# A change to a kernel

A Trainium2 kernel in raw Bass. Each change is traced through the code before it is run; then its result is given, and at the end why.

## The inputs

From the reference program:

~~~python
kernel_name = 'mk_flamingo_gated_d4_seqx_r8_47ca67'
~~~

The reference program's inputs, by name, type and shape:

~~~text
x: float32 [64, 64, 256]
ctx_2048: float32 [64, 64, 256]
_lenS2: int32 [64]
g_xattn: float32 [4]
g_ffn: float32 [4]
L0_ffn_router_weight: float32 [16, 256]
L0_ffn_router_bias: float32 [16]
L0_ffn_gate_up_proj: float32 [16, 256, 512]
L0_ffn_gate_up_proj_bias: float32 [16, 512]
L0_ffn_down_proj: float32 [16, 256, 256]
L0_ffn_down_proj_bias: float32 [16, 256]
L1_ffn_w_gate_up: float32 [1408, 256]
L1_ffn_w_down: float32 [256, 704]
L1_ffn_norm_weight: float32 [256]
L2_xattn_context_lens: int32 [1]
L2_xattn_Wq: float32 [256, 256]
L2_xattn_bq: float32 [256]
L2_xattn_gq: float32 [256]
L2_xattn_Wk: float32 [256, 256]
L2_xattn_bk: float32 [256]
L2_xattn_gk: float32 [256]
L2_xattn_Wv: float32 [256, 256]
L2_xattn_bv: float32 [256]
L2_xattn_Wk_img: float32 [256, 256]
L2_xattn_bk_img: float32 [256]
L2_xattn_gk_img: float32 [256]
L2_xattn_Wv_img: float32 [256, 256]
L2_xattn_bv_img: float32 [256]
L2_xattn_Wo: float32 [256, 256]
L2_xattn_bo: float32 [256]
L2_ffn_w_router: float32 [256, 128]
L2_ffn_w_gate: float32 [256, 1024]
L2_ffn_w_up: float32 [256, 1024]
L2_ffn_w_down: float32 [128, 256]
L2_ffn_amplitudes: float32 [128, 8, 2]
L2_ffn_expert_scale: float32 [128]
L2_ffn_shared_w_gate: float32 [256, 256]
L2_ffn_shared_w_up: float32 [256, 256]
L2_ffn_shared_w_down: float32 [256, 256]
L3_xattn_w_q: float32 [256, 256]
L3_xattn_b_q: float32 [256]
L3_xattn_w_k: float32 [256, 256]
L3_xattn_b_k: float32 [256]
L3_xattn_w_v: float32 [256, 256]
L3_xattn_b_v: float32 [256]
L3_xattn_w_k_img: float32 [256, 256]
L3_xattn_b_k_img: float32 [256]
L3_xattn_w_v_img: float32 [256, 256]
L3_xattn_b_v_img: float32 [256]
L3_xattn_w_o: float32 [256, 256]
L3_xattn_b_o: float32 [256]
L3_xattn_g_q: float32 [256]
L3_xattn_g_k: float32 [256]
L3_xattn_g_k_img: float32 [256]
L3_ffn_Wg: float32 [256, 8]
L3_ffn_w1: float32 [8, 256, 1024]
L3_ffn_w2: float32 [8, 1024, 256]
~~~

## The kernel

This version passes the check below. Parts that the changes do not touch are left out, as marked.

~~~python
from contextlib import ExitStack
import concourse.bass as bass
from concourse import mybir
F32 = mybir.dt.float32
BF16 = mybir.dt.bfloat16
U32 = mybir.dt.uint32
I32 = mybir.dt.int32
ALU = mybir.AluOpType
ACT = mybir.ActivationFunctionType
AX_X = mybir.AxisListType.X
P = 128
BATCH, SEQ, DIM = 64, 64, 256
TILES = BATCH * SEQ // P
KC = DIM // P
# ... lines 15 to 47 left out
    def __init__(self, eng, sem, step=0, per=0, base=0):
        self.eng, self.sem, self.step, self.per, self.base, self.n = eng, sem, step, per, base, 0
# ... lines 50 to 57 left out
        self.nc, self.ctx, self.sems, self.used = nc, ctx, ExitStack(), []
# ... lines 59 to 68 left out
        self.half = sb(ctx, "half", [P, 64], F32)
    def sb(self, ctx, name, shape, dt, side=None):
        return ctx.enter_context(self.nc.sbuf_tensor(name, shape, dt, side=side))
    def ps(self, ctx, name, shape, dt=F32):
        return ctx.enter_context(self.nc.psum_tensor(name, shape, dt))
    def sem(self, name):
        handle = self.sems.enter_context(self.nc.semaphore(name))
        self.used.append(handle.num)
        return handle
# ... lines 78 to 90 left out
def phase_front(core, x, ctx_tiles, g_xattn, g_ffn, ctxT_dram, q_pieces, k_pieces, n_pieces, pairs, slots):
# ... lines 92 to 99 left out
    gates_loaded, w_loaded, made, tanhed, ones_set = (core.sem("fr_" + k) for k in ("gl", "wl", "mk", "th", "on"))
# ... lines 101 to 109 left out
    with ExitStack() as ctx:
# ... lines 111 to 129 left out
        psS = core.ps(ctx, "fr_psS", [P, 512])
# ... lines 131 to 137 left out
        with nc.Block() as block:
# ... lines 139 to 188 left out
            def _(pool):
# ... lines 190 to 193 left out
                pool.memset(core.half[:, :], -0.5).then_inc(made, 1)
# ... lines 195 to 208 left out
                for g in range(NG):
# ... lines 210 to 214 left out
                    pool.tensor_tensor(core.rstd[:, group(g)], vareps[:, group(g)], core.half[:, 0:G], ALU.pow).then_inc(powed, 1)
# ... lines 216 to 259 left out
            def _(act):
# ... lines 261 to 270 left out
                for g in range(NG):
# ... lines 272 to 288 left out
                    act.activation(nrm[:, :, :, :], psS[:, 0:KC * G * H].rearrange("p (k g h) -> p k g h", k=KC, g=G), ACT.Sqrt).then_inc(rooted, 1)
# ... lines 290 to 378 left out
def phase_norms(core, name):
    nc = core.nc
    stats_done, aggr_done, powed = core.sem(name + "_stats"), core.sem(name + "_aggr"), core.sem(name + "_pow")
    with ExitStack() as ctx:
        stats = core.sb(ctx, name + "_st", [P, TILES, 6], F32)
        vareps = core.sb(ctx, name + "_ve", [P, TILES], F32)
        with nc.Block() as block:
# ... lines 386 to 395 left out
            def _(pool):
                pool.wait_ge(aggr_done, TILES + 1)
                pool.tensor_tensor(core.rstd[:, :], vareps[:, :], core.half[:, 0:TILES], ALU.pow).then_inc(powed, 1)
                pool.wait_ge(powed, 1)
def phase_project(core, name, E, result, weight_rows=None, weight_cols=None, bias=None, yT_all=None, squares=None, prefetch=None):
# ... lines 401 to 497 left out
def phase_topk(core, name, E, K, lg_all, score_all, gate, kind, capacity=None):
    nc = core.nc
    T = TILES
    chain, found, exped, posed, ioted = (core.sem(name + n) for n in ("_ch", "_fd", "_ex", "_ps", "_io"))
    with ExitStack() as ctx:
# ... lines 503 to 513 left out
        if capacity is not None:
            mask = core.sb(ctx, name + "_mask", [P, T, E], F32)
# ... lines 516 to 520 left out
        with nc.Block() as block:
# ... lines 522 to 539 left out
            def _(pe):
                if capacity is not None:
                    pe.wait_ge(posed, 1)
                    pe.wait_ge(ioted, 4)
                    pe.matmul(psR[:, 0:T * E], before[:, :], mask[:, :, :], start=True, stop=True).then_inc(found, 1)
                    pe.matmul(psC[:, 0:T * E], ones[:, :], mask[:, :, :], start=True, stop=True).then_inc(found, 1)
# ... lines 546 to 610 left out
def phase_split(core, name, src, pieces, l2norm):
# ... lines 612 to 619 left out
    made = core.sem(name + "_mk")
    n_store = PIECES
    with ExitStack() as ctx:
# ... lines 623 to 625 left out
        if l2norm:
# ... lines 627 to 631 left out
            psS = core.ps(ctx, name + "_psS", [P, 512])
            psT = core.ps(ctx, name + "_psT", [P, 512])
            psN = core.ps(ctx, name + "_psN", [P, G, DIM])
        with nc.Block() as block:
# ... lines 636 to 688 left out
            def _(act):
# ... lines 690 to 696 left out
                for i in range(-1, NG):
# ... lines 698 to 703 left out
                    if front:
                        act.wait_ge(summed, i + 2)
                        act.activation(nrm[:, :, :, :], psS[:, 0:KC * G * H].rearrange("p (k g h) -> p k g h", k=KC, g=G), ACT.Sqrt).then_inc(rooted, 1)
# ... lines 707 to 783 left out
    def __init__(self, core, ctx, name, q_pieces, k_pieces, early, held_first=2):
        self.core, self.name, self.early, self.held_first = core, name, early, held_first
# ... lines 786 to 789 left out
    def hold(self, ctx, part, slots, side=None):
# ... lines 791 to 794 left out
        tensor, at = self.held[operand][m]
# ... lines 796 to 807 left out
def phase_attend(core, name, slots, ctxT_dram, gate, scale, with_max, beside=None, prelude=None):
# ... lines 809 to 816 left out
    S_BANKS = 3 if with_max else 6
# ... lines 818 to 820 left out
    s_done = [core.sem(f"{n}_sd{b}") for b in range(2)]
# ... lines 822 to 825 left out
    exp_done, pv_done, out_done, gathered, v_laid, made, cleared, gated, inverted, scaled, added, ones_set = (
        core.sem(n + k) for k in ("_ex", "_pv", "_ov", "_ga", "_la", "_mk", "_cl", "_gt", "_iv", "_sc", "_ad", "_on"))
    with ExitStack() as ctx:
# ... lines 829 to 839 left out
        psS = core.ps(ctx, n + "_psS", [P, S_BANKS, 512])
# ... lines 841 to 844 left out
        def at_tile(operand, partitions, t, h, columns=slice(0, DIM)):
# ... lines 846 to 861 left out
        with nc.Block() as block:
# ... lines 863 to 905 left out
            def _(sp):
# ... lines 907 to 930 left out
                for t in range(TILES):
# ... lines 932 to 934 left out
                    if s < NS:
# ... lines 936 to 939 left out
                        elif with_max and t % 2:
# ... lines 941 to 947 left out
            def _(pe):
                def scores(t, h):
                    k = item(t, h)
                    if h == 0 and t % SLOT_TILES == 0:
                        s = t // SLOT_TILES
                        pe.wait_ge(qk_loaded[s % BUFS], 16 * LOADS * (s // BUFS + 1))
                    if k >= 2:
                        pe.wait_ge(ring_read, k - 1)
                    for f in range(2):
                        for b in range(2):
                            ins = pe.matmul(psM[:, k % 2, b, f * DIM:(f + 1) * DIM], at_tile("q", rows(b, ROWS), t, h, slice(f * P, (f + 1) * P)),
                                            at_tile("k", rows(b, ROWS), t, h), start=True, stop=True, tile_position=(HALF * b, 0))
                            if f == 1:
                                ins.then_inc(s_done[b], 1)
                def scores_t(t, h):
                    if h == 0:
                        if with_max:
                            pe.wait_ge(shift_loaded[t % 2], 64 * (t // 2 + 1))
                        elif t % SLOT_TILES == 0:
# ... lines 967 to 971 left out
                    for k in range(KC):
                        for b in range(2):
                            ins = pe.matmul(psS[:, (first + b) % S_BANKS, k * DIM:(k + 1) * DIM], at_tile("k", rows(b, KR), t, h, slice(k * P, (k + 1) * P)),
                                            at_tile("q", rows(b, KR), t, h), start=True, stop=True, tile_position=(HALF * b, 0))
                            if k == KC - 1:
                                ins.then_inc(st_done[b], 1)
                def values(t, part):
                    b, g, k = part // 4, part // 2 % 2, part % 2
                    if part == 0:
# ... lines 981 to 984 left out
                    for q in range(4):
                        ins = pe.matmul(psV[32 * q:32 * q + 2 * V, b, :], vt[:, t % 4, 2 * k + b, g, q, :], pt[:, probs(t, 4 * g + q), b, k, :],
                                        start=(g == 0 and k == 0), stop=(g == 1 and k == KC - 1), tile_position=(0, 32 * q))
# ... lines 988 to 993 left out
                def gather(t, out):
                    pe.wait_ge(out_done, t + 1)
                    for d in range(2):
                        for b in range(2):
                            ins = pe.matmul(out[HALF * b:HALF * b + HALF, d * DIM:(d + 1) * DIM], pick[:, d, :, :, :].rearrange("p g q d -> p (g q d)"),
                                            ov[:, t % 2, b, :], start=True, stop=True, tile_position=(0, HALF * b))
# ... lines 1000 to 1008 left out
                if with_max:
                    for h in range(HEADS):
                        scores(0, h)
                    scores(1, 0)
                    scores(1, 1)
                    turn_and_gather(-1)
                    for h in range(2, HEADS):
                        scores(1, h)
                for t in range(TILES):
                    for h in range(HEADS):
# ... lines 1019 to 1023 left out
                        if t and with_max:
                            for part in ((), (0,), (1,), (2,), (3,), (4,), (5,), (6, 7))[h]:
                                values(t - 1, part)
# ... lines 1027 to 1029 left out
                        if with_max:
                            if t + LEAD < TILES:
                                scores(t + LEAD, h)
                            if h == 1:
                                turn_and_gather(t)
                        elif t and h == 7:
# ... lines 1036 to 1038 left out
                for part in range(HEADS):
                    values(TILES - 1, part)
# ... lines 1041 to 1047 left out
            def _(act):
# ... lines 1049 to 1059 left out
                for t in range(TILES):
                    for h in range(HEADS):
                        if with_max:
                            for b in range(2):
                                act.wait_ge(st_done[b], HEADS * t + h + 1)
                                probs_free(t, h, b)
                                act.activation(pt[:, probs(t, h), b, :, :], psS[:, unit(t, h, b) % S_BANKS, :].rearrange("p (k c) -> p k c", k=KC),
                                               ACT.Exp, scale=scale).then_inc(exp_done, 1)
                        else:
# ... lines 1069 to 1072 left out
                            act.activation(pt[:, probs(t, h), :, :, :], psS[:, first:first + 2, :].rearrange("p b (k c) -> p b k c", k=KC),
# ... lines 1074 to 1079 left out
            def _(dve):
                def maxima(t, h):
                    k = item(t, h)
                    for b in range(2):
                        dve.wait_ge(s_done[b], HEADS * t + h + 1)
# ... lines 1085 to 1147 left out
def phase_turn_weights(core, name, pairs):
# ... lines 1149 to 1151 left out
    with ExitStack() as ctx:
        w = core.sb(ctx, name + "_w", [P, n, KC, DIM], F32)
        wt = core.sb(ctx, name + "_wt", [P, n, KC, DIM], F32)
        ps = core.ps(ctx, name + "_ps", [P, n, 512])
        with nc.Block() as block:
# ... lines 1157 to 1173 left out
            def _(act):
                for m in range(n):
                    act.wait_ge(turned, m + 1)
# ... lines 1177 to 1183 stand in the diff
    KBD = KC * 2 * CJ * SEQ
    VBD = 2 * (CH // 2) * 2 * CV
    def __init__(self, core, ctx, name, room_a, room_b, ctxT_dram, weights, kbd_dram, vbd_dram):
        n = self.name = name
        self.core, self.ctxT, self.weights = core, ctxT_dram, weights
        self.kbd_dram, self.vbd_dram = kbd_dram, vbd_dram
        self.w = room_a[:, 0:4, :].rearrange("p (l k) o -> p l k o", l=2)
        self.b = room_a[:, 4:6, :]
# ... lines 1192 to 1198 stand in the diff
        self.vbd = flat[:, 0:2 * self.VBD].rearrange("p (u c) -> p u c", u=2)
        self.query_gain = flat[:, 3584:4096].rearrange("p (l o) -> p l o", l=2)
        self.gained = core.sem(n + "_gn")
        self.square = flat[:, 3072:3072 + self.ITEMS]
        self.base = flat[:, 3200:3200 + self.ITEMS]
        self.rms = flat[:, 3328:3328 + self.ITEMS]
        self.mask = flat[:, 3456:3456 + CJ]
        self.psK = core.ps(ctx, n + "_psK", [P, 2, 512])
        self.psT = core.ps(ctx, n + "_psT", [P, 2, 512])
        self.made, self.w_loaded, self.projected, self.biased, self.squared, self.based, self.powed = (
            core.sem(n + k) for k in ("_mk", "_wl", "_pj", "_bi", "_sq", "_bs", "_pw"))
# ... lines 1210 to 1227 left out
    def sync(self, sp):
        def store_keys(i):
            u = i % 2
            sp.wait_ge(self.keys_laid, i + 1)
            sp.dma_start(self.kbd_dram[i // TILES][i % TILES], self.kbd[:, u, :]).then_inc(self.k_stored[u], 16)
# ... lines 1233 to 1245 left out
    def gpsimd_setup(self, pool):
        pool.memset(self.vbd, 0.0).then_inc(self.made, 1)
        pool.memset(self.mask, 1.0).then_inc(self.made, 1)
        pool.wait_ge(self.made, 2)
        for u in range(2):
# ... lines 1251 to 1266 stand in the diff
            pool.tensor_tensor(self.rms[:, i:i + 1], self.base[:, i:i + 1], self.core.half[:, 0:1], ALU.pow).then_inc(self.powed, 1)
    def tensor(self, pe):
        def project(i):
            layer, u = i // TILES, i % 2
            pe.wait_ge(self.loaded[i % 4], 16 * (i // 4 + 1))
            if i >= 2:
                pe.wait_ge(self.biased, i - 1)
            for k in range(KC):
                ins = pe.matmul(self.psK[:, u, :], self.ct[:, i % 4, k, :], self.w[:, layer, k, :], start=(k == 0), stop=(k == KC - 1))
            ins.then_inc(self.projected, 1)
# ... lines 1277 to 1285 left out
        for i in range(0, self.ITEMS, 2):
            project(i)
            project(i + 1)
# ... lines 1289 to 1293 left out
    def scalar(self, act):
        def square(i):
            act.wait_ge(self.biased, i + 1)
# ... lines 1297 to 1303 stand in the diff
                square(i)
                square(i + 1)
            if i >= 2:
                act.wait_ge(self.v_stored[u], 16 * (i // 2))
            for b in range(2):
                for hh in range(2):
                    src = self.kv[SEQ * b:SEQ * b + SEQ, i % 4, DIM:2 * DIM].rearrange("p (a h w) -> p a h w", h=2, w=CW)[:, :, hh, :]
                    dst = self.vbd[SEQ * hh:SEQ * hh + SEQ, u, :].rearrange("p (b a h w) -> p b a h w", b=2, h=2, w=CV)
                    ins = act.activation(dst[:, b, :, hh, 0:CW], src, ACT.Copy)
            ins.then_inc(self.values_laid, 1)
# ... lines 1314 to 1320 stand in the diff
        dve.wait_ge(self.projected, i + 1)
        if i >= 4:
            dve.wait_ge(self.values_laid, i - 3)
# ... lines 1324 to 1331 left out
    def lay(self, dve, i):
# ... lines 1333 to 1336 left out
        src = self.psT[:, u, 0:DIM].rearrange("p (x a c) -> p x a c", a=1, c=SEQ).broadcast_to([P, 2 * KC, CJ, SEQ])
        mask = self.mask.rearrange("p (a j b) -> p a j b", a=1, b=1).broadcast_to([P, 2 * KC, CJ, SEQ])
        dve.tensor_tensor(self.kbd[:, u, :].rearrange("p (x j c) -> p x j c", j=CJ, c=SEQ), src, mask, ALU.mult).then_inc(self.keys_laid, 1)
# ... lines 1340 to 1359 left out
def phase_cross(core, name, kbd_dram, vbd_dram, wq, bq, wo, bo, gate, prefetch=None):
    nc = core.nc
    n = name + "_"
    XC = DIM // 2
    NK = 4
    w_loaded, bias_scaled, bias_added = (core.sem(n + k) for k in ("wl", "bs", "ba"))
# ... lines 1366 to 1372 stand in the diff
    k_loaded = [core.sem(f"{n}kl{m}") for m in range(NK)]
    v_loaded = [core.sem(f"{n}vl{m}") for m in range(NK)]
    with ExitStack() as ctx:
        sb, ps = core.sb, core.ps
# ... lines 1377 to 1381 left out
        kbd = sb(ctx, n + "kbd", [P, NK, KC, 2, CJ * SEQ], F32)
        vbd = sb(ctx, n + "vbd", [P, NK, 2, CH // 2, 2 * CV], F32)
# ... lines 1384 to 1386 left out
        base = sb(ctx, n + "base", [P, TILES], F32)
# ... lines 1388 to 1392 left out
        qT = sb(ctx, n + "qT", [P, 3, KC, P], F32)
        prob = sb(ctx, n + "prob", [P, 2, CH, SEQ], F32)
        pT = sb(ctx, n + "pT", [P, 2, CH // 2, P], F32)
        mx = sb(ctx, n + "mx_sb", [P, CH], F32)
        rden = sb(ctx, n + "rden", [P, CH], F32)
        o = sb(ctx, n + "o", [P, 2, DIM], F32)
# ... lines 1399 to 1405 stand in the diff
        heads = psO[:, 0:CH * CV].rearrange("p (h w) -> p h w", w=CV)
        def ok(t):
            return 0 <= t < TILES
        with nc.Block() as block:
            @block.sync
            def _(sp):
# ... lines 1412 to 1416 left out
                def load_values(t):
                    if t >= NK:
                        sp.wait_ge(pv_done, t - NK + 1)
# ... lines 1420 to 1427 stand in the diff
                    if t == 8 and prefetch is not None:
                        prefetch(sp)
                load_values(TILES - 2)
                load_values(TILES - 1)
            @block.gpsimd
            def _(pool):
                pool.memset(ones[:, :], 1.0).then_inc(ones_made, 1)
                for s in range(-6, TILES + 1):
                    t = s + 6
                    if ok(t):
# ... lines 1438 to 1440 left out
                        pool.tensor_tensor(core.rstd[:, t:t + 1], vareps[:, t:t + 1], core.half[:, 0:1], ALU.pow).then_inc(rooted, 1)
# ... lines 1442 to 1448 left out
                    if ok(t):
                        pool.wait_ge(sum_copied, t + 1)
                        pool.tensor_scalar(base[:, t:t + 1], square[:, t:t + 1], CW / DIM, CW * 1e-6, ALU.mult, ALU.add).then_inc(q_based, 1)
                        pool.wait_ge(q_based, t + 1)
                        pool.tensor_tensor(rms[:, t:t + 1], base[:, t:t + 1], core.half[:, 0:1], ALU.pow).then_inc(q_rooted, 1)
# ... lines 1454 to 1460 left out
            def _(pe):
# ... lines 1462 to 1471 left out
                def project(t):
                    u = t % 2
                    if t == 0:
                        pe.wait_ge(w_loaded, 16 * 5)
                    pe.wait_ge(y_copied, t + 1)
                    if t:
                        pe.wait_ge(q_ready, t)
                    if t >= 7:
                        pe.wait_ge(added, t - 6)
                    for c in range(KC):
                        for k in range(KC):
                            ins = pe.matmul(psQ[:, 0, c * P:(c + 1) * P], wqs[:, k, c * P:(c + 1) * P], yT[:, u, k, :], start=(k == 0), stop=(k == KC - 1))
                    ins.then_inc(q_done, 1)
                def sum_squares(t):
# ... lines 1486 to 1488 left out
                    pe.wait_ge(q_added, t + 1)
                    pe.wait_ge(y_copied, min(t + 3, TILES))
# ... lines 1491 to 1510 stand in the diff
                    for r in range(2):
                        if t:
                            pe.wait_ge(p_copied, 2 * (t - 1) + r + 1)
                        for x in range(4):
                            h = CH // 2 * r + 2 * x
                            ins = pe.transpose(psP[:, r, x, :], prob[:, u, h:h + 2, :].rearrange("p h c -> p (h c)"), core.ident[:, :])
                        ins.then_inc(p_turned, 1)
                def values(t):
                    u, m = t % 2, t % NK
                    pe.wait_ge(p_copied, 2 * t + 2)
                    pe.wait_ge(v_loaded[m], 16 * (t // NK + 1))
                    if t:
                        pe.wait_ge(o_ready, t)
# ... lines 1524 to 1530 stand in the diff
                    ins.then_inc(pv_done, 1)
                def turn_out(t):
# ... lines 1533 to 1539 left out
                def project_out(t):
                    u = t % 2
                    pe.wait_ge(o_copied, t + 1)
                    pe.wait_ge(q_ready, min(t + 7, TILES))
                    if t:
                        pe.wait_ge(added, t)
                    for k in range(KC):
                        ins = pe.matmul(psQ[:, 1, :], oT[:, u, k, :], wos[:, k, :], start=(k == 0), stop=(k == KC - 1))
# ... lines 1548 to 1560 stand in the diff
                        sum_squares(s + 2)
                    if ok(s - 2):
                        turn_out(s - 2)
# ... lines 1564 to 1566 left out
            def _(act):
                for s in range(-4, TILES + 3):
# ... lines 1569 to 1582 left out
                    if ok(t):
                        act.wait_ge(shifted, t + 1)
# ... lines 1585 to 1587 left out
                    if ok(t):
                        act.wait_ge(q_ready, t + 1)
                        if t >= 2:
                            act.wait_ge(q_added, t - 1)
                        act.activation(sqT[:, t % 2, :, :], qT[:, t % 3, :, :], ACT.Square).then_inc(q_squared, 1)
# ... lines 1593 to 1603 left out
            def _(dve):
                dve.wait_ge(w_loaded, 16 * 5)
                dve.tensor_scalar(bias_out[:, :], bias_out[:, :], gate, None, ALU.mult).then_inc(bias_scaled, 1)
                for s in range(-6, TILES + 4):
# ... lines 1608 to 1616 left out
                    if ok(s + 6):
                        t = s + 6
                        dve.wait_ge(surveyed, t + 1)
# ... lines 1620 to 1628 stand in the diff
                            dve.wait_ge(p_turned, 2 * (t - 2) + 2)
                        dve.tensor_tensor(prob[:, t % 2, :, :], rows, mx[:, :].rearrange("p (h a) -> p h a", a=1).broadcast_to([P, CH, SEQ]),
                                          ALU.subtract).then_inc(shifted, 1)
                    if ok(s + 3):
# ... lines 1633 to 1640 stand in the diff
                    if ok(s + 5):
                        t = s + 5
                        dve.wait_ge(rooted, t + 1)
# ... lines 1644 to 1647 left out
                    if ok(s - 1):
                        t = s - 1
                        dve.wait_ge(pv_done, t + 1)
                        dve.reciprocal(rden[:, :], heads[:, :, CW]).then_inc(inverted, 1)
# ... lines 1652 to 1654 left out
                        dve.tensor_tensor(o[:, t % 2, :].rearrange("p (h w) -> p h w", w=CW), heads[:, :, 0:CW],
                                          rden[:, :].rearrange("p (h a) -> p h a", a=1).broadcast_to([P, CH, CW]), ALU.mult).then_inc(o_ready, 1)
# ... lines 1657 to 1659 left out
class BitPrelude:
    G = 4
    LAG = 6
    def __init__(self, core, ctx, gate_up, down, norm_weight):
        self.core, self.gate_up_dram, self.down_dram, self.norm_dram = core, gate_up, down, norm_weight
# ... lines 1665 to 1671 left out
        self.part = core.sb(ctx, "bp_part", [P, 2], F32)
# ... lines 1673 to 1682 left out
    def sum_weights(self, dve, m):
# ... lines 1684 to 1686 left out
        dve.tensor_reduce(self.part[:, m:m + 1], w[:, :, :].rearrange("p o i -> p (o i)"), AX_X, ALU.add, apply_absolute_value=True).then_inc(self.summed, 1)
    def root(self, pool, g):
        rows = slice(g * self.G, (g + 1) * self.G)
        var, half = self.core.mv[:, rows, 1], self.core.half[:, 0:self.G]
# ... lines 1691 to 1693 left out
        c.link(pool.tensor_tensor(self.tmp[:, 1, :], self.tmp[:, 0, :], half, ALU.pow))
# ... lines 1695 to 1697 left out
        c.link(pool.tensor_tensor(self.tmp[:, 3, :], self.tmp[:, 2, :], half, ALU.pow))
        c.link(pool.tensor_tensor(self.rr[:, rows], self.tmp[:, 3, :], self.tmp[:, 1, :], ALU.mult))
        c.close()
def phase_bit(core, prelude, gate):
# ... lines 1702 to 1705 left out
    made, total, mu_step, mu_ready, gu_cut, down_cut, cut_step, w_turned, w_copied = (
        core.sem(n + k) for k in ("mk", "to", "ms", "mr", "gc", "dc", "cs", "wt", "wc"))
# ... lines 1708 to 1710 left out
    with ExitStack() as ctx:
        sb, ps = core.sb, core.ps
# ... lines 1713 to 1723 left out
        qT = sb(ctx, n + "qT", [P, 2, G, KC, P], BF16)
# ... lines 1725 to 1744 left out
        def ok(t):
            return 0 <= t < TILES
# ... lines 1747 to 1753 left out
        with nc.Block() as block:
# ... lines 1755 to 1788 left out
            def _(pe):
                pe.wait_ge(made, 2)
                pe.matmul(psD[:, 0:2], ones[:, :], prelude.part[:, :], start=True, stop=True).then_inc(total, 1)
# ... lines 1792 to 1815 left out
                def gate_up(t):
# ... lines 1817 to 1819 left out
                    for b in range(4):
# ... lines 1821 to 1824 left out
                        for k in range(KC):
                            ins = pe.matmul(psG[:, b, 0:HALF], qT[:, t // G % 2, t % G, k, :], guT[:, k, b * HALF:(b + 1) * HALF],
# ... lines 1827 to 1866 left out
            def _(act):
# ... lines 1868 to 1881 left out
                def copy_inputs(g):
# ... lines 1883 to 1885 left out
                    act.activation(qT[:, g % 2, :, :, :], psI[:, :].rearrange("p (j k c) -> p j k c", j=G, k=KC), ACT.Copy).then_inc(i_copied, 1)
# ... lines 1887 to 2007 left out
    K, I = 8, 128
# ... lines 2009 to 2020 left out
def phase_basis_ffn(core, wg, wu, ws, wd, loaded, w_router, amplitudes, expert_scale, gate):
    nc = core.nc
    K, I, E, TOP = 8, 128, 128, 4
# ... lines 2024 to 2029 left out
    g_done, u_done, s_done, g_tanhed, s_tanhed, glued, s_glued, shared, m_turned, m_copied, down_done, added, basised, mixing, mixed = (
        core.sem(n + k) for k in ("g", "u", "s", "gt", "st", "gl", "sg", "sh", "mt", "mc", "d", "a", "bb", "mi", "mx"))
    with ExitStack() as ctx:
        sb, ps = core.sb, core.ps
# ... lines 2034 to 2065 left out
        psS = ps(ctx, n + "psS", [P, 512])
# ... lines 2067 to 2070 left out
        def ok(t):
            return 0 <= t < TILES
        def column(tile, t):
            return tile[:, t:t + 1]
        with nc.Block() as block:
# ... lines 2076 to 2081 left out
            def _(pool):
                pool.iota(iota[:, :], pattern=[[1, E]], base=0, channel_multiplier=0,
                          allow_small_or_imprecise_dtypes=True).then_inc(numbered, 1)
                for t in range(TILES):
# ... lines 2086 to 2088 left out
                    pool.tensor_tensor(column(core.rstd, t), column(vareps, t), core.half[:, 0:1], ALU.pow).then_inc(rooted, 1)
                pool.wait_ge(rooted, TILES)
            @block.tensor
            def _(pe):
# ... lines 2093 to 2135 left out
                def share(t):
# ... lines 2137 to 2140 left out
                    ins.then_inc(s_done, 1)
# ... lines 2142 to 2179 left out
            def _(act):
# ... lines 2181 to 2194 left out
                for s in range(-2, TILES + 1):
# ... lines 2196 to 2218 left out
                    if ok(s):
                        act.wait_ge(s_done, s + 1)
                        if s >= 1:
                            act.wait_ge(shared, s)
                        act.activation(ths[:, :], psS[:, 0:DIM], ACT.Tanh, scale=0.5).then_inc(s_tanhed, 1)
# ... lines 2224 to 2226 left out
            def _(dve):
# ... lines 2228 to 2273 left out
                def shared_rows(t):
                    dve.wait_ge(s_tanhed, t + 1)
                    dve.wait_ge(s_done, t + 1)
                    dve.scalar_tensor_tensor(out=ths[:, :], in0=ths[:, :], scalar=1.0, in1=psS[:, 0:DIM], op0=ALU.add, op1=ALU.mult).then_inc(s_glued, 1)
# ... lines 2278 to 2338 left out
def phase_slots(core, name, E, K, lg_all, weight, slot, gate, capacity=None, expert_of=None):
    nc = core.nc
    T = TILES
# ... lines 2342 to 2344 left out
    with ExitStack() as ctx:
# ... lines 2346 to 2353 left out
        mask = sb(ctx, name + "_mask", [P, T, E], F32)
# ... lines 2355 to 2359 left out
        before = sb(ctx, name + "_before", [P, P], F32)
# ... lines 2361 to 2369 left out
        with nc.Block() as block:
# ... lines 2371 to 2389 left out
            def _(pe):
                pe.wait_ge(posed, 1)
                pe.wait_ge(ioted, 5)
                pe.matmul(psR[:, 0:T * E], before[:, :], mask[:, :, :], start=True, stop=True).then_inc(found, 1)
                pe.matmul(psC[:, 0:T * E], ones[:, :], mask[:, :, :], start=True, stop=True).then_inc(found, 1)
# ... lines 2395 to 2454 left out
def phase_scatter(core, name, K, slot, rows_in, limit, mark, prefetch, pairs=None):
# ... lines 2456 to 2524 left out
def phase_route_scatter(core, w_router, weight, rows_in, limit, mark, gate, prefetch):
# ... lines 2526 to 2534 left out
    with ExitStack() as ctx:
        sb = core.sb
        wr = sb(ctx, n + "wr", [P, KC, E], F32)
        before = sb(ctx, n + "before", [P, P], F32)
# ... lines 2539 to 2553 left out
        mask = sb(ctx, n + "mask", [P, 2, G, E], F32)
# ... lines 2555 to 2567 left out
        with nc.Block() as block:
# ... lines 2569 to 2573 left out
            def _(pool):
# ... lines 2575 to 2586 left out
                def root(h):
                    pool.wait_ge(eased, h + 1)
                    both = slice(2 * h * G, 2 * (h + 1) * G)
                    pool.tensor_tensor(core.rstd[:, both], vareps[:, both], core.half[:, 0:2 * G], ALU.pow).then_inc(rooted, 1)
# ... lines 2591 to 2661 left out
            def _(dve):
# ... lines 2663 to 2681 left out
                def choose(g):
# ... lines 2683 to 2700 left out
                    dve.tensor_tensor(mask[:, v, :, :], hot[:, v, 0, :, :], hot[:, v, 1, :, :], ALU.add).then_inc(masked, 1)
                def carry_on(g):
# ... lines 2703 to 2707 left out
                    for j in range(G):
                        dve.wait_ge(carried, g * (G + 1) + j + 1)
                        dve.tensor_tensor(prefix[:, j + 1, :], prefix[:, j, :], mask[:, g % 2, j, :], ALU.add).then_inc(carried, 1)
# ... lines 2711 to 2746 left out
class TokenRows:
    BATCH = 16
    def __init__(self, core, ctx, name, K, tiles, mark, rows_out):
        self.core, self.K, self.tiles, self.mark, self.rows_out = core, K, tiles, mark, rows_out
# ... lines 2751 to 2753 left out
        self.same = core.sb(ctx, name + "_same", [P, self.BATCH, K], F32)
# ... lines 2755 to 2786 left out
def phase_combine(core, name, K, weight, rows_out, out=None):
# ... lines 2788 to 2792 left out
    with ExitStack() as ctx:
        rows = core.sb(ctx, name + "_rows", [P, BUFS, K, DIM], F32)
        stats = core.sb(ctx, name + "_stats", [P, TILES, 6], F32)
        vareps = core.sb(ctx, name + "_ve", [P, TILES], F32)
        with nc.Block() as block:
# ... lines 2798 to 2833 left out
            if out is None:
                @block.gpsimd
                def _(pool):
                    pool.wait_ge(aggr_done, TILES + 1)
                    pool.tensor_tensor(core.rstd[:, :], vareps[:, :], core.half[:, 0:TILES], ALU.pow).then_inc(powed, 1)
                    pool.wait_ge(powed, 1)
def phase_combine_split(core, name, K, weight, rows_out, q_pieces, slots):
# ... lines 2841 to 2846 left out
    made, weighed, paired, summed, added, stats_done, aggr_done, eps_done, powed = (
        core.sem(name + k) for k in ("_mk", "_wg", "_pa", "_su", "_ad", "_st", "_ag", "_ep", "_pw"))
# ... lines 2849 to 2853 left out
    with ExitStack() as ctx:
        sb = core.sb
        rows = sb(ctx, name + "_rows", [P, BUFS, K, DIM], F32)
# ... lines 2857 to 2865 left out
        psS = core.ps(ctx, name + "_psS", [P, 512])
# ... lines 2867 to 2870 left out
        with nc.Block() as block:
# ... lines 2872 to 2903 left out
            def _(pool):
# ... lines 2905 to 2922 left out
                for i in range(NG):
# ... lines 2924 to 2926 left out
                    pool.tensor_tensor(core.rstd[:, group(i)], vareps[:, group(i)], core.half[:, 0:G], ALU.pow).then_inc(powed, 1)
# ... lines 2928 to 2966 left out
            def _(act):
# ... lines 2968 to 2974 left out
                for i in range(NG + 3):
                    if 0 <= i - 2 < NG:
                        act.wait_ge(head_summed, i - 1)
                        act.activation(nrm[:, :, :, :], psS[:, 0:KC * G * H].rearrange("p (k g h) -> p k g h", k=KC, g=G), ACT.Sqrt).then_inc(rooted, 1)
# ... lines 2979 to 3045 left out
        self.core, self.gate_up, self.gate_up_b, self.down, self.down_b = core, gate_up, gate_up_b, down, down_b
# ... lines 3047 to 3087 left out
        sb, ps = core.sb, core.ps
# ... lines 3089 to 3232 left out
def phase_experts3(core, rows_in, rows_out, w1, w2, w1s, w2s, w_loaded):
    nc = core.nc
    E, F, D = 8, 1024, DIM
    R = 2 * P
# ... lines 3237 to 3243 left out
    with ExitStack() as ctx:
        sb, ps = core.sb, core.ps
# ... lines 3246 to 3257 left out
        with nc.Block() as block:
# ... lines 3259 to 3280 left out
            def _(sp):
# ... lines 3282 to 3291 left out
                def pair(j, last):
# ... lines 3293 to 3305 left out
            def _(pe):
# ... lines 3307 to 3326 left out
                def project(j, g):
                    i, u, m = j * NG + g, g % 2, g // GR
                    pe.wait_ge(relued, j * (NG * 4) + (g * 4 + 4))
                    wait_count(pe, out_ready, j * NG + (g - 1))
                    for tt in range(2):
                        for f in range(FC):
                            ins = pe.matmul(psD[:, u, tt * D:(tt + 1) * D], hT[:, u, f, tt * P:(tt + 1) * P],
                                            w2s[:, m, f, :], start=(f == 0), stop=(f == FC - 1))
                    ins.then_inc(down_done, 1)
                def pair(j, last):
# ... lines 3337 to 3361 left out
def flamingo_decoder(nc, a, out):
# ... lines 3363 to 3368 left out
    kbd = [dram(f"kbd{k}", [TILES, P, KeysValues.KBD]) for k in range(2)]
# ... lines 3370 to 3376 left out
        core = Core(nc, ctx)
# ... lines 3378 to 3458 left out
~~~

## The check

Each version is built for the chip and then run in the instruction-level simulator with its race detector on. The run must end, and the outputs must be finite and agree with the reference within bounds. A version can fail by a data race, a semaphore race, a deadlock, NaN or inf, wrong values, a read of memory that it has not written, or a refusal by the build. The simulator fills memory that was never written with NaN and refuses most reads of bytes that still belong to an earlier tile. The race detector takes semaphore waits and drains, with what follows from them, as order. Queue order serves between TensorE's matmuls and transposes, except in the row-tile case below; on another engine it does not order a compute instruction's write after an earlier compute instruction's read, whatever the distance. It also counts as data races, when nothing orders them, two engines on one PSUM bank and 32-partition quadrant, reads included; two matmuls from different row tiles of one tiling mode into one bank and quadrant; and two Pool instructions in which different Q7 cores both read or both write the same 16 partitions, the cores being counted from each operand's start partition. A wait on an engine's compute instruction covers its earlier compute instructions. Most reads of SBUF or PSUM bytes last written under another tensor's name are refused, padding included.

## Change 1, to the kernel above

~~~diff
--- before.py
+++ after.py
@@ -1177,7 +1177,8 @@
                     act.activation(wt[:, m, :, :], ps[:, m, :].rearrange("p (k o) -> p k o", k=KC), ACT.Copy).then_inc(copied, 1)
 CH = 16
 CW = DIM // CH
-CJ = 4
+CJ = 2
+CR = CJ * CW
 CV = CW + 1
 class KeysValues:
     ITEMS = 2 * TILES
@@ -1192,7 +1193,7 @@
         self.gain = room_a[:, 6, :].rearrange("p (l o) -> p l o", l=2)
         self.kn = room_a[:, 7, :].rearrange("p (u o) -> p u o", u=2)
         self.kv = room_a[:, 8:12, :]
-        self.kbd = room_a[:, 12:16, :].rearrange("p (u x) c -> p u (x c)", u=2)
+        self.kbd = room_a[:, 12:14, :]
         flat = room_b[:, :, :].rearrange("p e c -> p (e c)")
         self.ct = flat[:, 1088:2112].rearrange("p (u k c) -> p u k c", u=4, k=KC)
         self.junk = flat[:, 2112:2112 + DIM]
@@ -1251,16 +1252,17 @@
             v = self.vbd[:, u, :].rearrange("p (x h w) -> p x h w", h=2, w=CV)
             for hh in range(2):
                 pool.memset(v[SEQ * hh:SEQ * hh + SEQ, :, hh, CW], 1.0).then_inc(self.made, 1)
-        for half in range(2):
-            rows = self.mask[SEQ * half:SEQ * half + SEQ, :]
+        pool.wait_ge(self.made, 6)
+        for part in range(P // CR):
+            rows = self.mask[CR * part:CR * part + CR, :]
             pool.affine_select(out=rows, in_=rows, compare_op=ALU.is_ge, fill=0.0, base=0,
                                pattern=[[-CW, CJ]], channel_multiplier=1).then_inc(self.made, 1)
-        pool.wait_ge(self.made, 8)
-        for half in range(2):
-            rows = self.mask[SEQ * half:SEQ * half + SEQ, :]
+        pool.wait_ge(self.made, 10)
+        for part in range(P // CR):
+            rows = self.mask[CR * part:CR * part + CR, :]
             pool.affine_select(out=rows, in_=rows, compare_op=ALU.is_ge, fill=0.0, base=CW - 1,
                                pattern=[[CW, CJ]], channel_multiplier=-1).then_inc(self.made, 1)
-        pool.wait_ge(self.made, 10)
+        pool.wait_ge(self.made, 14)
     def gpsimd(self, pool, tile):
         for i in (2 * tile, 2 * tile + 1):
             pool.wait_ge(self.based, i + 1)
@@ -1297,7 +1299,7 @@
             if i:
                 act.wait_ge(self.squared, i)
             act.activation(self.junk, self.kv[:, i % 4, 0:DIM], ACT.Square, accum_out=self.square[:, i:i + 1]).then_inc(self.squared, 1)
-        act.wait_ge(self.made, 10)
+        act.wait_ge(self.made, 14)
         for i in range(self.ITEMS):
             u = i % 2
             if u == 0:
@@ -1314,7 +1316,7 @@
     def vector_setup(self, dve):
         dve.wait_ge(self.w_loaded, 16 * 12)
         dve.tensor_tensor(self.gain, self.gain, self.query_gain, ALU.mult).then_inc(self.gained, 1)
-        dve.wait_ge(self.made, 10)
+        dve.wait_ge(self.made, 14)
         dve.wait_ge(self.gained, 1)
     def bias(self, dve, i):
         layer, u = i // TILES, i % 2
@@ -1366,7 +1368,7 @@
     surveyed, averaged, eased, rooted, y_ready, y_turned, y_copied = (core.sem(n + k) for k in ("sv", "av", "es", "rt", "yr", "yt", "yc"))
     q_done, q_ready, q_squared, q_added, q_summed, sum_copied, q_based, q_rooted, ones_made = (
         core.sem(n + k) for k in ("qd", "qr", "qs", "qa", "qu", "uc", "qb", "qo", "om"))
-    s_done = [core.sem(f"{n}sd{r}") for r in range(2)]
+    s_done = [core.sem(f"{n}sd{g}") for g in range(2 * CJ)]
     maxed, shifted, exped, p_turned, p_copied, pv_done, inverted, o_ready = (
         core.sem(n + k) for k in ("mx", "sf", "ex", "pt", "pc", "pv", "iv", "or"))
     o_turned, o_copied, out_done, added = (core.sem(n + k) for k in ("ot", "oc", "od", "ad"))
@@ -1399,7 +1401,7 @@
         oT = sb(ctx, n + "oT", [P, 2, KC, P], F32)
         psT = ps(ctx, n + "psT", [P, 2, DIM])
         psQ = ps(ctx, n + "psQ", [P, 2, DIM])
-        psS = ps(ctx, n + "psS", [P, 2, KC, CJ * SEQ])
+        psS = ps(ctx, n + "psS", [P, 2, KC, 2, CJ * SEQ])
         psP = ps(ctx, n + "psP", [P, 2, 4, P])
         psO = ps(ctx, n + "psO", [P, 512])
         psU = ps(ctx, n + "psU", [P, 512])
@@ -1420,8 +1422,8 @@
                     sp.dma_start(vbd[:, t % NK, :, :, :].rearrange("p b a c -> p (b a c)"), vbd_dram[t]).then_inc(v_loaded[t % NK], 16)
                 for t in range(TILES):
                     if t >= NK:
-                        for r in range(2):
-                            sp.wait_ge(s_done[r], t - NK + 1)
+                        for g in range(2 * CJ):
+                            sp.wait_ge(s_done[g], t - NK + 1)
                     sp.dma_start(kbd[:, t % NK, :, :, :].rearrange("p k b c -> p (k b c)"), kbd_dram[t]).then_inc(k_loaded[t % NK], 16)
                     if t >= 2:
                         load_values(t - 2)
@@ -1491,20 +1493,25 @@
                     if t:
                         pe.wait_ge(sum_copied, t)
                     pe.matmul(psT[:, 1, 0:1], sqsum[:, u, :], ones[:, :], start=True, stop=True).then_inc(q_summed, 1)
-                def scores(t):
+                def scores(t, j):
                     u, m = t % 3, t % NK
-                    pe.wait_ge(q_ready, t + 1)
-                    pe.wait_ge(k_loaded[m], 16 * (t // NK + 1))
-                    if t:
-                        pe.wait_ge(shifted, t)
+                    if j == 0:
+                        pe.wait_ge(q_ready, t + 1)
+                        pe.wait_ge(k_loaded[m], 16 * (t // NK + 1))
+                        if t:
+                            pe.wait_ge(shifted, t)
+                    else:
+                        for r in range(2):
+                            pe.wait_ge(s_done[r], t + 1)
                     for k in range(KC):
                         for b in range(2):
                             for r in range(2):
-                                rows = slice(SEQ * r, SEQ * r + SEQ)
-                                ins = pe.matmul(psS[SEQ * b:SEQ * b + SEQ, r, k, :], qT[rows, u, k, SEQ * b:SEQ * b + SEQ],
-                                                kbd[rows, m, k, b, :], start=True, stop=True, tile_position=(SEQ * r, SEQ * b))
+                                g = 2 * j + r
+                                rows = slice(CR * g, CR * g + CR)
+                                ins = pe.matmul(psS[SEQ * b:SEQ * b + SEQ, r, k, j, :], qT[rows, u, k, SEQ * b:SEQ * b + SEQ],
+                                                kbd[rows, m, k, b, :], start=True, stop=True, tile_position=(CR * g, SEQ * b))
                                 if k == KC - 1 and b == 1:
-                                    ins.then_inc(s_done[r], 1)
+                                    ins.then_inc(s_done[g], 1)
                 def turn_probs(t):
                     u = t % 2
                     pe.wait_ge(exped, t + 1)
@@ -1524,7 +1531,7 @@
                     for r in range(2):
                         for k in range(KC):
                             for j in range(2):
-                                pair = 4 * k + 2 * r + j
+                                pair = 4 * k + 2 * j + r
                                 for b in range(2):
                                     ins = pe.matmul(psO[SEQ * b:SEQ * b + SEQ, 2 * CV * pair:2 * CV * (pair + 1)], pT[:, u, 4 * r + 2 * k + j, SEQ * b:SEQ * b + SEQ],
                                                     vbd[:, m, b, pair, :], start=True, stop=True, tile_position=(0, SEQ * b))
@@ -1548,13 +1555,17 @@
                     ins.then_inc(out_done, 1)
                 for s in range(-4, TILES + 3):
                     if ok(s + 1):
-                        scores(s + 1)
+                        scores(s + 1, 0)
                     if ok(s + 4):
                         turn_y(s + 4)
-                    if ok(s):
-                        turn_probs(s)
                     if ok(s + 3):
                         project(s + 3)
+                    elif ok(s):
+                        turn_probs(s)
+                    if ok(s + 1):
+                        scores(s + 1, 1)
+                    if ok(s) and ok(s + 3):
+                        turn_probs(s)
                     if ok(s - 1):
                         values(s - 1)
                     if ok(s + 2):
@@ -1620,9 +1631,9 @@
                         dve.bn_aggr(core.mv[:, t, :], stats[:, t % 2, :]).then_inc(averaged, 1)
                     if ok(s + 1):
                         t = s + 1
-                        for r in range(2):
-                            dve.wait_ge(s_done[r], t + 1)
-                        rows = psS[:, :, :, :].rearrange("p r k (j c) -> p (r k j) c", c=SEQ)
+                        for g in range(2 * CJ):
+                            dve.wait_ge(s_done[g], t + 1)
+                        rows = psS[:, :, :, :, :].rearrange("p r k j (h c) -> p (r k j h) c", c=SEQ)
                         dve.tensor_reduce(mx[:, :], rows, AX_X, ALU.max).then_inc(maxed, 1)
                         dve.wait_ge(maxed, t + 1)
                         if t >= 2:
@@ -1633,8 +1644,8 @@
                         t = s + 3
                         dve.wait_ge(q_done, t + 1)
                         if t >= 3:
-                            for r in range(2):
-                                dve.wait_ge(s_done[r], t - 2)
+                            for g in range(2 * CJ):
+                                dve.wait_ge(s_done[g], t - 2)
                             dve.wait_ge(q_squared, t - 2)
                         dve.tensor_tensor(qT[:, t % 3, :, :], psQ[:, 0, :].rearrange("p (k c) -> p k c", k=KC),
                                           bias_q[:, :].rearrange("p (k a) -> p k a", a=1).broadcast_to([P, KC, P]), ALU.add).then_inc(q_ready, 1)
~~~

### Trace

1. The hunks, in order.
- `CJ` 4 to 2, new `CR = 32` (`CW = 16`); `KBD` falls from 1024 to 512; `mask` is [128, 2]; `kbd`, `kbd_dram` shrink.
- `self.kbd` becomes `room_a[:, 12:14, :]`.
- `gpsimd_setup`: new wait `made >= 6`; two rounds of four `affine_select` on 32 partitions; waits 10 and 14.
- `scalar`, `vector_setup`: wait on `made` 10 to 14.
- `s_done`: four semaphores.
- `psS` becomes [P, 2, 2, 2, 128].
- SP load of `kbd` waits on four `s_done`.
- `scores(t, j)`: row tiles of 32 at `CR * g`, new wait for j = 1.
- `values`: `pair = 4k + 2j + r`.
- PE loop: `scores` split in two, `turn_probs` moved.
- DVE: two waits over four `s_done`, new view `rows`.

2. Shapes and space. `self.kv = room_a[:, 8:12, :]` is sliced up to `2 * DIM`, so a row holds 512 values; `self.kbd[:, u, :]` is one row, 512 = `KBD`. `lay` views it as x = 4, j = 2, c = 64, matching `src` and `mask` at [P, 4, 2, 64]. `kbd` per slot: 2·2·128 = 512. `psS` per partition: 2·2·2·128·4 = 4096 bytes, as before (2·2·256·4); index r steps 2048 bytes, so r is the bank. Semaphores rise by two per `phase_cross`; the total cannot be formed.

3. Counts on `made`. Two memsets give 2, four ones-memsets give 6, four selects give 10, four more give 14. Pool waits at 2, 6, 10, 14; ACT and DVE wait at 14. Each Pool wait follows exactly that many issued increments, so no other increment can meet it. The counts agree.

4. Do the selects race on Q7 cores? The check counts cores from each operand's start partition. The four selects of a round touch partitions 0-31, 32-63, 64-95, 96-127 of `mask`, disjoint, so no 16 partitions are shared. Against `pool.memset(self.mask, 1.0)`, where partitions 32-47 fall to core 2 but to core 0 of part 1's select, `pool.wait_ge(self.made, 2)` gives order. The ones-memsets write `vbd` from partition 0 and 64, and `made >= 6` now separates them from the selects. Round 2 rereads round 1 behind `made >= 10`.

5. Mask values. With p counted from the operand's start, which the unchanged `base=0` for each half already implied, round 1 keeps p − 16j ≥ 0 and round 2 keeps 15 − p + 16j ≥ 0. For p in 0..31: column 0 is 1 on p 0-15, column 1 on p 16-31. So in each 32 partitions, column h selects head h of that pair.

6. Head order. Chunk k, partition p holds head 8k + p/16. Row tile g covers heads 8k + 2g + h, with g = 2j + r, so `psS[., r, k, j, (h c)]` holds head 8k + 4j + 2r + h, pair 4k + 2j + r. The view `(r k j h)` puts it at index 8r + 4k + 2j + h of `prob`. `turn_probs` takes `h = 8r + 2x`, so x = 2k + j, and `pT` index 4r + 2k + j holds pair 4k + 2j + r. This is the new `pair`: r=0, k=0, j=1 gives 2 (heads 4, 5, tile g=2, partitions 64-95 of chunk 0); r=1, k=1, j=0 gives 5 (heads 10, 11); r=1, k=1, j=1 gives 7. All eight pairs are written once. The copy `psP` to `pT` is left out and unchanged. `mx` shares the order of `rows`.

7. Legality. Operands start at partition 0, 32, 64, 96 and `tile_position=(CR * g, SEQ * b)` matches both the operand start and the output start, as the Trainium skill, "TensorE: Matmul & The Clock Gate", requires, 96 included. Output is 64 partitions by 128 columns within a bank. Each matmul has `start=True, stop=True` and overwrites, so cleared bits harm nothing. The view merges r, k, j, h with steps 512, 256, 128, 64, contiguous.

8. Row tiles in one bank. Bank r is now written by tile r (j=0) and tile 2 + r (j=1), in the same quadrants. The Trainium skill, "PSUM — Partial Sum Buffer", says different row tiles cannot use one bank at once and software must order them. Within one call, r=0 and r=1 use different banks. Is j=1 ordered after j=0? It waits `s_done[0], s_done[1] >= t + 1`. `s_done[0]` sits on k=1, b=1, r=0, the last write of tile 0, and `s_done[1]` on the last of tile 1; each covers earlier ones. Is j=0 of t+1 ordered after j=1 of t? `pe.wait_ge(shifted, t)`: for t=1, `shifted >= 1` follows DVE's wait on `s_done[0..3] >= 1`. Both directions close. The same wait keeps PE out of `psS` while DVE reads tile t−1, and j=1 comes behind it on PE; DVE reads only after all four semaphores.

9. Semaphore values. Each `s_done[g]` rises once per tile. PE waits for t+1 before tile t+1 can be issued, and `shifted` holds the next increment. SP at t=4 waits for 1 on all four before refilling `kbd` slot 0, covering both readers; at t=31 it waits for 28. DVE at t=3 waits `s_done[g] >= 1` before rewriting `qT` slot 0. The waits `q_ready` and `k_loaded` at j=0 precede j=1 on the same sequencer.

10. Coverage of the loop. s=−4: `turn_y(0)`; the `elif` fails. s=−1: `scores(0,0)`, `turn_y(3)`, `project(2)`, `scores(0,1)`. s=0..28: `turn_probs(s)` after `scores(s+1,1)`. s=29, 30, 31: `project` is over and the `elif` runs `turn_probs(s)`. s=30 issues both halves of tile 31. Every tile is turned once, before `values(s-1)`.

11. Can the new order deadlock? PE step s: `scores(s+1,0)`, `turn_y(s+4)`, `project(s+3)`, `scores(s+1,1)`. DVE step s waits for all four `s_done >= s+2` at its `ok(s + 1)` block, so nothing before `scores(s+1,1)` may need later DVE work of step s. `project(s+3)` waits `y_copied >= s+4` (tile s+3, turned at PE step s−1), `q_ready >= s+3` (tile s+2, DVE step s−1), and `added >= s−3` (tile s−4, whose `project_out` lies in an earlier PE step). `y_ready` for tile s+4 comes from the `ok(s + 5)` block at DVE step s−1. The `elif` case waits `exped >= s+1`, resting on `shifted` of tile s from DVE step s−1, and `p_copied` of tile s−1, turned a step earlier. With `turn_probs(s)` later, DVE needs `p_turned` of tile s−1 only. The waits of `turn_y` and the ACT step offsets are left out. No printed wait forms a cycle.

12. Does swapping `project(s+3)` ahead of `turn_probs(s)` lose an order? `project` writes `psQ` half 0, in the bank whose half 1 DVE reads for `added`; its own waits on `q_ready` and `added` are kept. Formerly it also inherited `exped` and `p_copied`, which concern `prob` and `psP`, buffers it does not touch. The next `project_out` that could precede it stands at the end of step s−1, and DVE's add for that tile shares the bank; the offsets of both are left out. At DVE step s the order of that add against the `s_done` wait matters, and the earlier position of `project` gave no printed wait on it either beyond `added >= t − 6`. This point stays partly open.

13. Weighing. No fault follows from the printed lines. The riskiest new access is the second row tile writing bank r of `psS`, closed by `pe.wait_ge(s_done[r], t + 1)` and `pe.wait_ge(shifted, t)`. The remaining risks, in rank, are a bank conflict on `psQ` from the moved `project`, a refusal of the 32-row tile, and a cycle through lines left out. The forecast is a pass.

Verdict before the run: it passes the check (chance of passing: 77 in 100).

### Result

The version passed the check. It also gave the right result on a Trainium2 chip.

## Why change 1 passed

A near version failed with a data race:

~~~text
RaceCondition: Serialization hazard (Pool instruction with Q7 core 2 writing SBUF partitions 32-47 then Pool instruction with Q7 core 0 writing SBUF partitions 32-47): the earlier instruction is Pool instruction #176 and engine Pool is only synchronized with Pool instructions through #173 when the current instruction issues; two Q7 cores both reading, or both writing, the same 16 SBUF partitions at the same time can corrupt data and hang the Pool engine (seen on trn2 hardware). Make the Pool engine wait for the earlier instruction's completion before it issues the current one.
Earlier instruction:
[cut]
~~~

From that version to this one:

~~~diff
--- before.py
+++ after.py
@@ -1253,4 +1253,5 @@
             for hh in range(2):
                 pool.memset(v[SEQ * hh:SEQ * hh + SEQ, :, hh, CW], 1.0).then_inc(self.made, 1)
+        pool.wait_ge(self.made, 6)
         for part in range(P // CR):
             rows = self.mask[CR * part:CR * part + CR, :]
@@ -1500,4 +1501,7 @@
                         if t:
                             pe.wait_ge(shifted, t)
+                    else:
+                        for r in range(2):
+                            pe.wait_ge(s_done[r], t + 1)
                     for k in range(KC):
                         for b in range(2):
@@ -1557,7 +1561,9 @@
                     if ok(s + 3):
                         project(s + 3)
+                    elif ok(s):
+                        turn_probs(s)
                     if ok(s + 1):
                         scores(s + 1, 1)
-                    if ok(s):
+                    if ok(s) and ok(s + 3):
                         turn_probs(s)
                     if ok(s - 1):
~~~

The weakest place was the Pool queue in `gpsimd_setup`, where the `affine_select` calls now start at partitions 0, 32, 64 and 96. The line that keeps it right is `pool.wait_ge(self.made, 6)`.

The rule comes from the check's description and the message: two unordered Pool instructions race when different Q7 cores both read, or both write, the same 16 partitions, cores being counted from each operand's start partition, whichever tensors they touch. On trn2 this has been seen to corrupt data and hang the engine, as the message says; no chip run of the near version is shown.

A ones-memset with hh = 0 writes `vbd` partitions 0-63, so core 2 writes 32-47. The select of part 1 starts at 32, so core 0 writes 32-47. These are the cores in the message. If Pool ids run in code order, #173 is likely the `mask` memset (covered by `made >= 2`), #176 the memset for u = 1, hh = 0, and the current instruction part 1's select. The near version waited only for 2; the wait for 6 covers all four ones-memsets.

The earlier kernel needed no such wait: ones-memsets and selects both started at 0 and 64, so the cores matched.

The trace in hindsight. Step 4 decided it: it counted cores from the start partition, put partitions 32-47 on core 2 against core 0, and noted that `made >= 6` separates the ones-memsets from the selects. It worked the core numbers for the `mask` memset, while the message likely names a ones-memset. Steps 2, 6, 11 and 12 rested on left-out lines: the row width of `room_a` (inferred from the `kv` slice), the copy to `pT`, the waits of `turn_y`, and the offsets around `psQ`. The pass settles the three doubts of step 13 for the check: no `psQ` bank conflict, no refusal of 32-row tiles, no cycle. Dropping step 8's `s_done[r]` wait alone was not run.

To carry over. When a change moves the start partition or partition count of a Pool instruction, count the Q7 cores from each operand's start for it and for every earlier Pool instruction not yet covered by a wait or a drain, other tensors included; where different cores both read, or both write, the same 16 partitions, a wait or an explicit drain must cover the earlier one.
